# A change to a kernel

A Trainium2 kernel in raw Bass. Each change is traced through the code before it is run; then its result is given, and at the end why.

## The inputs

From the reference program:

~~~python
kernel_name = 'mk_xattn_ffn_d1_seqx_r8_5beb38'
~~~

The reference program's inputs, by name, type and shape:

~~~text
x: float32 [4, 256, 512]
ctx_1024: float32 [4, 64, 128]
mask_SxS2_ff0: float32 [256, 64]
L0_ffn_w1: float32 [1792, 512]
L0_ffn_w1_scale: float32 [14, 4]
L0_ffn_w3: float32 [1792, 512]
L0_ffn_w3_scale: float32 [14, 4]
L0_ffn_w2: float32 [512, 1792]
L0_ffn_w2_scale: float32 [4, 14]
~~~

## The kernel

This version passes the check below. Parts that the changes do not touch are left out, as marked.

~~~python
from contextlib import ExitStack
import numpy as np
import concourse.bass as bass
from concourse import mybir
F32 = mybir.dt.float32
F32R = mybir.dt.float32r
ALU = mybir.AluOpType
ACT = mybir.ActivationFunctionType
AX = mybir.AxisListType
P = 128
B, S, T, D, INTER = 4, 256, 64, 512, 1792
OCTS = D // P
GROUPS = 8
HALVES = T // 32
TB = S // 32
BLOCK = 2 * S
TILE = 128
CHUNKS = INTER // P
STEPS = B * CHUNKS
SLOTS = 3 * CHUNKS
EPS = 1e-5
SCALE = 0.25
RING = 9
H_BUFS = 3
LAG = 2
RAW = 2
ATTS = 4
def chunk_of(n):
    return n % CHUNKS if n // CHUNKS % 2 == 0 else CHUNKS - 1 - n % CHUNKS
def plan_loads():
    loads, of_step, held = [], [], {}
    for n in range(STEPS):
        c = chunk_of(n)
        if c not in held:
            if len(held) < RING:
                slot, free = len(held), None
            else:
                after = [chunk_of(m) for m in range(n, STEPS)]
                last = {k: max(m for m in range(n) if chunk_of(m) == k) for k in held}
                out = max(held, key=lambda k: (after.index(k) if k in after else STEPS, -last[k]))
                slot, free = loads[held.pop(out)][1], last[out]
            held[c] = len(loads)
            loads.append((c, slot, free))
        of_step.append(held[c])
    return loads, of_step
LOADS, LOAD_OF = plan_loads()
EARLY = 6
LATER = CHUNKS - RING
def piece_slots():
    at = {}
    for m in range(EARLY, 3 * CHUNKS):
        at.setdefault((m - EARLY) * (SLOTS - 4) // (3 * CHUNKS - EARLY), []).append(divmod(m, 3))
    for k in range(CHUNKS, len(LOADS)):
        p, j = 1 + (k - CHUNKS) // LATER, (k - CHUNKS) % LATER
        for kind in range(3):
            at.setdefault(SLOTS * p + 3 * (3 + 2 * j) + 2 * kind, []).append((k, kind))
    return at
PIECES = piece_slots()
ROUNDED_BY_ACT = (0,)
def nt(b, which, j):
    return 4 * b + 2 * which + j
OCTET_AT = {OCTS * b + o: [6 + 6 * o, SLOTS + 1 + 7 * o, 2 * SLOTS + 1 + 7 * o][b - 1] for b in range(1, B) for o in range(OCTS)}
SCORE = {at: q for q, at in OCTET_AT.items()}
SHIFT = {at + 3: q for q, at in OCTET_AT.items()}
VALUE = {at + 5: q for q, at in OCTET_AT.items()}
NORM_AT = {(1, 0): (0, 4), (1, 1): (32, 37), (2, 0): (34, 40), (2, 1): (SLOTS + 30, SLOTS + 35),
           (3, 0): (SLOTS + 32, SLOTS + 38), (3, 1): (2 * SLOTS + 30, 2 * SLOTS + 35)}
TURN = {turn: norm for norm, (turn, back) in NORM_AT.items()}
BACK = {back: norm for norm, (turn, back) in NORM_AT.items()}
def build(nc, xq, xr, kd, vd, mask, sel, scales, w1, w3, w2, out):
    with ExitStack() as ctx:
        def sb(name, shape, dt=F32):
            return ctx.enter_context(nc.sbuf_tensor(name, shape, dt))
        def sem(name):
            return ctx.enter_context(nc.semaphore(name))
        xs = sb("xs", [P, OCTS, B * S])
        kt = sb("kt", [P, B, GROUPS * HALVES, 32])
        vp = sb("vp", [P, B, OCTS, 32])
        mask_split = sb("mask_split", [P, S], F32R)
        sel_p = sb("sel_p", [P, 2, HALVES, 32], F32R)
        ident = sb("ident", [P, P])
        pick = sb("pick", [P, 4, 2])
        pick_top = sb("pick_top", [P, 8])
        rowsel = sb("rowsel", [P, 4, 2, T], F32R)
        ones_p = sb("ones_p", [P, 2, 16])
        nhalf = sb("nhalf", [P, 2])
        norms = 4 * B
        stat6 = sb("stat6", [P, norms, 6])
        mv = sb("mv", [P, norms, 2])
        ve = sb("ve", [P, norms])
        root = sb("root", [P, norms])
        newton = sb("newton", [P, norms, 2])
        rstd = sb("rstd", [P, norms])
        x_tok = sb("x_tok", [P, 2, D])
        xn = sb("xn", [P, OCTS, S])
        xn_hi = sb("xn_hi", [P, 2, OCTS, S], F32R)
        xn_lo = sb("xn_lo", [P, 2, OCTS, S], F32R)
        max2 = sb("max2", [P, 2, 32])
        maxs = sb("maxs", [P, 3, 32])
        max_rows = sb("max_rows", [P, 2, S], F32R)
        tops = sb("tops", [P, 2, 4, 4, 8])
        e = sb("e", [P, 3, 4, S])
        mask_raw = e[:, 1, 0, :]
        sel_raw = e[:, 1, 2:4, :].rearrange("p r s -> p (r s)")[:, 0:(HALVES + 1) * P].rearrange("p (h x) -> p h x", x=P)
        sums_t = sb("sums_t", [P, TB, 2, 16])
        inv = sb("inv", [P, 2 * TB, 2])
        rows = sb("rows", [P, S])
        att = sb("att", [P, ATTS, S])
        scl = sb("scl", [P, CHUNKS, 3, OCTS])
        w_raw = sb("w_raw", [P, 3, RAW, OCTS, P])
        w_hi = sb("w_hi", [P, RING, 3, OCTS, P], F32R)
        w_lo = sb("w_lo", [P, RING, 3, OCTS, P], F32R)
        top_sel = e[:, 2, 0:2, :].rearrange("p r s -> p (r s)").rearrange("p (z t) -> p z t", t=T)
        top_rows = e[:, 2, 2, :]
# ... lines 115 to 120 left out
        s_ps = ctx.enter_context(nc.psum_tensor("s_ps", [P, 4, BLOCK], F32))
        f_ps = ctx.enter_context(nc.psum_tensor("f_ps", [P, 4, BLOCK], F32))
# ... lines 123 to 144 left out
        ln_rstd = sem("ln_rstd")
        ln_norm = sem("ln_norm")
        x_back = sem("x_back")
        xn_done = sem("xn_done")
        xn_hi_done = sem("xn_hi_done")
        xn_lo_done = sem("xn_lo_done")
        xs_read = sem("xs_read")
        tok_done = sem("tok_done")
        top_max = sem("top_max")
        top_turned = sem("top_turned")
        rows_done = sem("rows_done")
        s_done = sem("s_done")
        m_done = sem("m_done")
        sh_done = sem("sh_done")
        e_done = sem("e_done")
        v_done = sem("v_done")
        a_done = sem("a_done")
        r_done = sem("r_done")
        wd_done = [sem(f"wd_done{kind}") for kind in range(3)]
        w_hi_done = [sem(f"w_hi_done{kind}") for kind in range(3)]
        w_lo_done = [sem(f"w_lo_done{kind}") for kind in range(3)]
        g_done = sem("g_done")
        u_done = sem("u_done")
        y_done = sem("y_done")
        th_done = sem("th_done")
        tg_done = sem("tg_done")
        h_done = sem("h_done")
        h_hi_done = sem("h_hi_done")
        h_lo_done = sem("h_lo_done")
        y_taken = sem("y_taken")
        FOURS = [s_ps, f_ps]
        def half_exp(j, i):
            return FOURS[j][:, :, i * S:(i + 1) * S], e[:, (2 * j + i) % 3, :, :]
        def half_out(j):
            return [s_ps[:, 2 - 2 * j + k, :] for k in range(2)]
        def t_bank(b, which, j):
            if (b, which) == (0, 0):
                return f_ps[:, 2 + j, :]
            return s_ps[:, 2 + j, :] if which == 0 or b == 0 else s_ps[:, j, :]
        def tokens(b, j):
            return slice(b * S + j * TILE, b * S + (j + 1) * TILE)
        def key_rows(b, r, w):
            row = 32 * r + 16 * w
            return kt[row:row + 16, b, :, :], kd[b].rearrange("(w r d) x (q t) -> w r d x q t", w=2, r=4, q=4)[w, r, :, :, r, :]
        block = ctx.enter_context(nc.Block())
        @block.sync
        def _(sp):
            def load_x(b):
                for j in range(2):
                    sp.dma_start(xs[:, :, tokens(b, j)], xr[b, :, :, j * TILE:(j + 1) * TILE]).then_inc(in_x[2 * b + j], 16)
            def load_keys(b, row_tiles):
                for r in row_tiles:
                    for w in range(2):
                        dst, src = key_rows(b, r, w)
                        sp.dma_start(dst, src).then_inc(in_k[b], 16)
            def load_values(b):
                groups = vd[b].rearrange("p (o w h) c -> p o w h c", w=2, h=2)
                for w in range(2):
                    for half in range(HALVES):
                        row = 64 * w + 32 * half
                        sp.dma_start(vp[row:row + 32, b, :, :], groups[0:32, :, w, half, 0:32]).then_inc(in_v[b], 16)
            def load_weights(k):
                for kind in range(3):
                    if k >= RAW:
                        sp.wait_ge(w_lo_done[kind], k - RAW + 1)
                    sp.dma_start(w_raw[:, kind, k % RAW, :, :], [w1, w3, w2][kind][LOADS[k][0], :, :, :])\
                      .then_inc(in_w[kind][k % RAW], 16)
            def store(b):
                for half in range(2):
                    sp.wait_ge(y_taken, 2 * b + half + 1)
                    sp.dma_start(out[b // 2, :, 2 * half:2 * half + 2, b % 2 * S:b % 2 * S + S],
                                 xs[:, 2 * half:2 * half + 2, b * S:(b + 1) * S]).then_inc(out_done, 16)
            sp.dma_start(sel_raw[:, HALVES, :], sel[:, HALVES, :]).then_inc(in_ident, 16)
            load_x(0)
            load_keys(0, range(2))
            sp.dma_start(scl[:, :, :, :], scales).then_inc(in_scl, 16)
            load_weights(0)
            load_values(0)
            load_weights(1)
            load_x(1)
            load_keys(1, range(4))
            load_values(1)
            for k in range(2, len(LOADS)):
                load_weights(k)
                if k in (4, 9):
                    load_x((k + 1) // 5 + 1)
                if k in (5, 10):
                    load_keys(k // 5 + 1, range(0, 2))
                if k in (6, 11):
                    load_keys(k // 5 + 1, range(2, 4))
                if k in (7, 12):
                    load_values(k // 5 + 1)
                if k >= CHUNKS and (k - CHUNKS) % LATER == RAW - 1:
                    store((k - CHUNKS) // LATER)
            store(B - 1)
            sp.wait_ge(out_done, 16 * 2 * B)
        @block.tensor
        def _(pe):
            def warm(count):
                for _ in range(count):
                    pe.matmul(s_ps[:, 0, :], zeros[:, 0:P], zeros[:, :], start=True, stop=True)
            def turn(b, which, j):
                if which == 0:
                    pe.wait_ge(in_x[2 * b + j], 16)
                    if b >= 2:
                        pe.wait_ge(a_done, OCTS * b)
                else:
                    pe.wait_ge(r_done, OCTS * (b + 1))
                dst = t_bank(b, which, j)
                for o in range(OCTS):
                    last = pe.transpose(dst[:, o * P:(o + 1) * P], xs[:, o, tokens(b, j)], ident[:, :])
                last.then_inc(x_turned, 1)
            def back(b, which, j):
                k = nt(b, which, j)
                pe.wait_ge(ln_norm, k + 1)
                dst = t_bank(b, which, j)
                for o in range(OCTS):
                    last = pe.transpose(dst[:, o * P:(o + 1) * P], x_tok[:, k % 2, o * P:(o + 1) * P], ident[:, :])
                last.then_inc(x_back, 1)
            select = sel_p[:, :, :, :].rearrange("p w h t -> p (w h t)")
            def keys(b, o, r):
                return kt[32 * r:32 * r + 32, b, 4 * o:4 * o + 4, :].rearrange("p x t -> p (x t)")
            def token_masks(j, banks):
                for dst in banks:
                    pe.matmul(dst.rearrange("p (o x) -> p o x", o=OCTS), mask_split[:, j * TILE:(j + 1) * TILE],
                              select.unsqueeze(1).broadcast_to([P, OCTS, P]), start=True, stop=False, skip_group_check=True)
            def token_scores(j):
                pe.wait_ge(xn_done, j + 1)
                banks = [s_ps, f_ps][j]
                for o in range(OCTS):
                    for r in range(4):
                        last = pe.matmul(banks[:, r, o * P:(o + 1) * P], xn[32 * r:32 * r + 32, o, j * TILE:(j + 1) * TILE],
                                         keys(0, o, r), start=False, stop=(o == OCTS - 1), skip_group_check=True)
                last.then_inc(tok_done, 1)
            def half_scores(j):
                banks = FOURS[j]
                at = slice(j * TILE, (j + 1) * TILE)
                pe.wait_ge(top_max, j + 1)
                pe.transpose(banks[:, 3, 0:P], tops[:, j, :, :, :].rearrange("p r k z -> p (r k z)"), ident[:, :]).then_inc(top_turned, 1)
                for r in range(4):
                    if r == 3:
# ... lines 286 to 288 left out
                for o in range(OCTS):
                    for r in range(4):
                        last = pe.matmul(banks[:, r, o * TILE:(o + 1) * TILE], keys(0, o, r), xn[32 * r:32 * r + 32, o, at],
                                         start=False, stop=False, skip_group_check=True)
                last.then_inc(s_done, 2)
            def half_shift(j):
                if j == 0:
                    pe.wait_ge(sel_done, 1)
                at = slice(j * TILE, (j + 1) * TILE)
                for o in range(OCTS):
                    for r in range(4):
                        row = slice(32 * r, 32 * r + 32)
                        last = pe.matmul(FOURS[j][:, r, o * TILE:(o + 1) * TILE],
                                         top_sel[row, 2 * o:2 * o + 2, :].rearrange("p w t -> p (w t)"), top_rows[row, at],
                                         start=False, stop=True, skip_group_check=True)
                last.then_inc(sh_done, 2)
            def half_values(j, i):
                if (j, i) == (0, 0):
                    pe.wait_ge(in_v[0], 16 * 4)
                pe.wait_ge(e_done, 2 if j == 0 else 3 + i)
                weights = half_exp(j, i)[1]
                values, sums = [dst[:, i * S:(i + 1) * S] for dst in half_out(j)]
                for o in range(2):
                    for r in range(4):
                        pe.matmul(values[32 * r:32 * r + 32, o * TILE:(o + 1) * TILE], vp[:, 0, 2 * i + o, :],
                                  weights[:, r, o * TILE:(o + 1) * TILE], start=True, stop=True, skip_group_check=True)
                for r in range(4):
                    last = pe.matmul(sums[32 * r:32 * r + 32, :], ones_p[:, :, :].rearrange("p w d -> p (w d)"), weights[:, r, :],
                                     start=True, stop=True, skip_group_check=True)
                last.then_inc(v_done, 1)
            def sum_turn_input(j):
                pe.wait_ge(a_done, 2)
                for o in range(OCTS):
                    last = pe.matmul(t_bank(0, 1, j)[:, o * P:(o + 1) * P], xs[:, o, tokens(0, j)], ident[:, :],
                                     start=(o == 0), stop=False, skip_group_check=True)
                last.then_inc(xs_read, 1)
            def sum_turn_attention(j):
                pe.wait_ge(a_done, 2 * j + 2)
                for o in range(OCTS):
                    last = pe.matmul(t_bank(0, 1, j)[:, o * P:(o + 1) * P], att[:, o, j * TILE:(j + 1) * TILE], ident[:, :],
                                     start=False, stop=(o == OCTS - 1), skip_group_check=True)
                last.then_inc(x_turned, 1)
            def scores(q):
                b, o = divmod(q, OCTS)
                if o == 0:
                    pe.wait_ge(xn_done, 2 * (b + 1))
                    pe.wait_ge(in_k[b], 16 * 8)
                for r in range(4):
                    if r == 3:
                        pe.wait_ge(a_done, q)
                    pe.matmul(s_ps[:, r, 0:S], select, mask_split[:, :], start=True, stop=False, skip_group_check=True)
                for r in range(4):
                    last = pe.matmul(s_ps[:, r, 0:S], keys(b, o, r), xn[32 * r:32 * r + 32, o, :], start=False, stop=False,
                                     skip_group_check=True)
                last.then_inc(s_done, 1)
            def shift(q):
                pe.wait_ge(m_done, q - OCTS + 1)
                if q == OCTS:
                    pe.wait_ge(sel_done, 2)
                for r in range(4):
                    last = pe.matmul(s_ps[:, r, 0:S], rowsel[:, r, :, :].rearrange("p w t -> p (w t)"), max_rows[:, q % 2, :],
                                     start=False, stop=True, skip_group_check=True)
                last.then_inc(sh_done, 1)
            def values(q):
                b, o = divmod(q, OCTS)
                if o == 0:
                    pe.wait_ge(in_v[b], 16 * 4)
                pe.wait_ge(e_done, q + 1)
                dst = s_ps[:, 3, :]
                for r in range(4):
                    pe.matmul(dst[32 * r:32 * r + 32, 0:S], vp[:, b, o, :], e[:, q % 3, r, :], start=True, stop=True)
                for r in range(4):
                    last = pe.matmul(dst[32 * r:32 * r + 32, S:2 * S], ones_p[:, :, :].rearrange("p w d -> p (w d)"),
                                     e[:, q % 3, r, :], start=True, stop=True)
                last.then_inc(v_done, 1)
            def attention(slot):
                if slot in VALUE:
                    values(VALUE[slot])
                if slot in SCORE:
                    scores(SCORE[slot])
                if slot in SHIFT:
                    shift(SHIFT[slot])
                for j in range(2):
                    if slot in TURN:
                        turn(*TURN[slot], j)
                    if slot in BACK:
                        back(*BACK[slot], j)
            def hidden_half(n, kind):
                b, k = n // CHUNKS, LOAD_OF[n]
                ring = LOADS[k][1]
                if kind == 0 and n % CHUNKS == 0:
                    pe.wait_ge(xn_hi_done, 2 * (b + 1))
                    pe.wait_ge(xn_lo_done, 2 * (b + 1))
                if n == 0:
                    pe.wait_ge(a_done, OCTS)
                pe.wait_ge(w_hi_done[kind], k + 1)
                pe.wait_ge(w_lo_done[kind], k + 1)
                if n > 0:
                    pe.wait_ge([tg_done, h_done][kind], n)
                dst = [g_ps, u_ps][kind][:, 0:S]
                for o in range(OCTS):
                    pe.matmul(dst, w_hi[:, ring, kind, o, :], xn_hi[:, b % 2, o, :], start=(o == 0), stop=False)
                    pe.matmul(dst, w_lo[:, ring, kind, o, :], xn_hi[:, b % 2, o, :], start=False, stop=False)
                    last = pe.matmul(dst, w_hi[:, ring, kind, o, :], xn_lo[:, b % 2, o, :], start=False, stop=(o == OCTS - 1))
                last.then_inc([g_done, u_done][kind], 1)
            def output_step(n):
                b, k = n // CHUNKS, LOAD_OF[n]
                ring = LOADS[k][1]
                if n % CHUNKS == 0 and n > 0:
                    pe.wait_ge(y_taken, 2 * b)
                pe.wait_ge(w_hi_done[2], k + 1)
                pe.wait_ge(w_lo_done[2], k + 1)
                pe.wait_ge(h_hi_done, n + 1)
                pe.wait_ge(h_lo_done, n + 1)
                hi, lo = h_hi[:, n % H_BUFS, :], h_lo[:, n % H_BUFS, :]
                for o in range(OCTS):
# ... lines 405 to 410 left out
                    if o % 2 == 1:
                        last.then_inc(y_done, 1)
            def step(n):
                hidden_half(n, 0)
                if n < STEPS - CHUNKS:
                    attention(3 * n)
                hidden_half(n, 1)
                if n < STEPS - CHUNKS:
                    attention(3 * n + 1)
                if n >= LAG:
                    output_step(n - LAG)
                if n < STEPS - CHUNKS:
                    attention(3 * n + 2)
# ... lines 424 to 460 left out
        def _(dve):
            links = [0]
            def after(ins):
                links[0] += 1
                ins.then_inc(dve_link, 1)
                return links[0]
            def link(ins):
                dve.wait_ge(dve_link, after(ins))
            def statistics(b, which, j):
                k = nt(b, which, j)
                dve.wait_ge(x_turned, k + 1)
                link(dve.bn_stats(stat6[:, k, :], t_bank(b, which, j)))
                if b > 0:
                    dve.bn_aggr(mv[:, k, :], stat6[:, k, :]).then_inc(ln_stat, 1)
                else:
                    link(dve.bn_aggr(mv[:, k, :], stat6[:, k, :]))
                    dve.tensor_scalar(ve[:, k:k + 1], mv[:, k, 1:2], EPS, None, ALU.add).then_inc(ln_stat, 1)
            def newton_of(k):
                dve.wait_ge(ln_stat, k + 1)
                dve.wait_ge(ln_root, k // 2 + 1)
                v, y, t, z = ve[:, k:k + 1], root[:, k:k + 1], newton[:, k, 0:1], newton[:, k, 1:2]
                link(dve.tensor_scalar(t, y, y, v, ALU.mult, ALU.mult))
                link(dve.tensor_scalar(z, t, -0.5, 1.5, ALU.mult, ALU.add))
                dve.tensor_scalar(rstd[:, k:k + 1], z, y, None, ALU.mult).then_inc(ln_rstd, 1)
            def normalise(b, which, j):
                k = nt(b, which, j)
                dve.wait_ge(ln_stat, k + 1)
                dve.wait_ge(ln_rstd, k + 1)
                if k >= 2:
                    dve.wait_ge(x_back, k - 1)
                dve.tensor_scalar(x_tok[:, k % 2, :], t_bank(b, which, j), mv[:, k, 0:1], rstd[:, k:k + 1],
                                  ALU.subtract, ALU.mult).then_inc(ln_norm, 1)
            def low_half(b, j):
                dve.wait_ge(xn_hi_done, 2 * b + j + 1)
                at = (slice(None), b % 2, slice(None), slice(j * TILE, (j + 1) * TILE))
                dve.tensor_tensor(xn_lo[at], t_bank(b, 1, j).rearrange("p (o t) -> p o t", o=OCTS), xn_hi[at].bitcast(F32),
                                  ALU.subtract).then_inc(xn_lo_done, 1)
            def token_maxima(j):
                dve.wait_ge(tok_done, j + 1)
                dve.tensor_reduce(tops[:, j, :, 0, :], FOURS[j][:, :, :].rearrange("p r (z t) -> p r z t", t=T), AX.X,
                                  ALU.max).then_inc(top_max, 1)
            def half_weigh(j):
                values, sums = half_out(j)
                blocks = xn[:, 2 * j:2 * j + 2, :].rearrange("p o s -> p (o s)").rearrange("p (a c) -> p a c", c=32)
                inverse = x_tok[:, j, :]
                dve.wait_ge(v_done, 2 * j + 2)
                link(dve.transpose(blocks, sums.rearrange("p (a c) -> p a c", c=32)))
                link(dve.reciprocal(inv[:, :, :], blocks.rearrange("p a (w d) -> p a w d", w=2)[:, :, :, 0]))
                link(dve.transpose(inverse.rearrange("p (a w d) -> p a w d", w=2, d=16),
                                   inv[:, :, :].unsqueeze(3).broadcast_to([P, 2 * TB, 2, 16])))
                dve.tensor_tensor(att[:, :, j * TILE:(j + 1) * TILE], values.rearrange("p (o t) -> p o t", o=OCTS),
                                  inverse.rearrange("p (o t) -> p o t", o=OCTS), ALU.mult).then_inc(a_done, 2)
            def maxima(q):
                dve.wait_ge(s_done, q + 1)
# ... lines 515 to 521 left out
                with nc.allow_low_precision(reason="the low half of the maximum, after its rounded high half"):
                    link(dve.tensor_reduce(maxs[:, 2, :].bitcast(F32R), maxs[:, 0:2, :].rearrange("p k x -> p x k"), AX.X, ALU.add,
                                           negate=True))
                dve.wait_ge(a_done, q)
                parts = maxs[:, 1:3, :].rearrange("p k x -> p x k").unsqueeze(3)
                link(dve.transpose(rows[:, :].rearrange("p (x k c) -> p x k c", k=2, c=4), parts.broadcast_to([P, 32, 2, 4])))
                dve.wait_ge(sh_done, q - 1)
                dve.tensor_reduce(max_rows[:, q % 2, :], rows[:, :].unsqueeze(2), AX.X, ALU.max).then_inc(m_done, 1)
                dve.wait_ge(m_done, q - OCTS + 1)
            def weigh(q):
                src = s_ps[:, 3, :]
                dve.wait_ge(v_done, q + 1)
                link(dve.transpose(sums_t[:, :, :, :].rearrange("p a w d -> p a (w d)"),
                                   src[:, S:2 * S].rearrange("p (a c) -> p a c", c=32)))
                link(dve.reciprocal(inv[:, 0:TB, :], sums_t[:, :, :, 0]))
                dve.wait_ge(a_done, q)
                link(dve.transpose(rows[:, :].rearrange("p (a w d) -> p a w d", w=2, d=16),
                                   inv[:, 0:TB, :].unsqueeze(3).broadcast_to([P, TB, 2, 16])))
                dve.wait_ge(r_done, max(q - ATTS + 1, OCTS))
                dve.tensor_tensor(att[:, q % ATTS, :], src[:, 0:S], rows[:, :], ALU.mult).then_inc(a_done, 1)
            def gate(n):
                dve.wait_ge(th_done, n + 1)
                dve.scalar_tensor_tensor(out=tg[:, :], in0=th[:, :], scalar=1.0, in1=g_ps[:, 0:S], op0=ALU.add,
                                         op1=ALU.mult).then_inc(tg_done, 1)
            def hidden(n):
                dve.wait_ge(u_done, n + 1)
                dve.wait_ge(tg_done, n + 1)
                if n >= 2:
                    dve.wait_ge(h_lo_done, n - 1)
                dve.tensor_tensor(h[:, n % 2, :], tg[:, :], u_ps[:, 0:S], ALU.mult).then_inc(h_done, 1)
            def output(b):
                dve.wait_ge(r_done, OCTS * (b + 1))
                for half in range(2):
                    dve.wait_ge(y_done, 2 * CHUNKS * b + 2 * (CHUNKS - 1) + half + 1)
                    stream = xs[:, 2 * half:2 * half + 2, b * S:(b + 1) * S]
                    dve.tensor_tensor(stream, y_ps[:, half, :].rearrange("p (o t) -> p o t", o=2), stream,
                                      ALU.add).then_inc(y_taken, 1)
            def round_weights(k, kind):
                c, slot, free = LOADS[k]
                dve.wait_ge(wd_done[kind], OCTS * (k + 1))
                if free is not None:
                    dve.wait_ge([g_done, u_done, y_done][kind], [1, 1, 2][kind] * (free + 1))
                dve.tensor_reduce(w_hi[:, slot, kind, :, :], w_raw[:, kind, k % RAW, :, :].unsqueeze(3), AX.X,
                                  ALU.max).then_inc(w_hi_done[kind], 1)
            def attention(slot):
                if slot - 1 in VALUE:
                    weigh(VALUE[slot - 1])
                if slot - 1 in SCORE:
                    maxima(SCORE[slot - 1])
                for j in range(2):
                    if slot - 1 in TURN:
                        statistics(*TURN[slot - 1], j)
                    if slot + 1 in BACK:
                        normalise(*BACK[slot + 1], j)
                    if slot - 1 in BACK and BACK[slot - 1][1] == 1:
                        low_half(BACK[slot - 1][0], j)
            def step(n):
                for third in range(3):
                    if third == 1:
                        gate(n)
                    if third == 2:
                        hidden(n)
                    if third == 0 and n % CHUNKS == LAG and n > CHUNKS:
                        output(n // CHUNKS - 1)
                    if n < STEPS - CHUNKS:
                        attention(3 * n + third)
                    for k, kind in PIECES.get(3 * n + third - 1, []):
                        if kind not in ROUNDED_BY_ACT:
                            round_weights(k, kind)
            dve.wait_ge(in_ident, 16)
            dve.tensor_reduce(ident[:, :], sel_raw[:, HALVES, :].unsqueeze(2), AX.X, ALU.max, negate=True).then_inc(ident_done, 1)
            dve.tensor_reduce(pick_top[:, :], sel_raw[:, HALVES, :].rearrange("p (r k z) -> p z r k", r=4, k=4)[:, :, :, 0], AX.X,
                              ALU.add).then_inc(pick_done, 1)
            dve.tensor_reduce(pick[:, :, :], sel_raw[:, HALVES, :].rearrange("p (w x k c) -> p x w k c", w=2, x=8, k=2)[:, 0:4, :, :, 0],
                              AX.X, ALU.add, negate=True).then_inc(pick_done, 1)
            statistics(0, 0, 0)
            statistics(0, 0, 1)
# ... lines 599 to 617 left out
        def _(act):
            def first_half(b, j):
                act.wait_ge(x_back, nt(b, 0, j) + 1)
                if b >= 1:
                    act.wait_ge(s_done, OCTS * b)
                act.activation(xn[:, :, j * TILE:(j + 1) * TILE], t_bank(b, 0, j).rearrange("p (o t) -> p o t", o=OCTS),
                               ACT.Copy).then_inc(xn_done, 1)
            def high_half(b, j):
                act.wait_ge(x_back, nt(b, 1, j) + 1)
                if b >= 2:
                    act.wait_ge(u_done, CHUNKS * (b - 1))
                act.activation(xn_hi[:, b % 2, :, j * TILE:(j + 1) * TILE],
                               t_bank(b, 1, j).rearrange("p (o t) -> p o t", o=OCTS), ACT.Copy).then_inc(xn_hi_done, 1)
            def exponent(q):
                act.wait_ge(sh_done, q + 1)
                act.wait_ge(v_done, q - 2)
                act.activation(e[:, q % 3, :, :], s_ps[:, :, 0:S], ACT.Exp, scale=SCALE).then_inc(e_done, 1)
            def half_exponent(j, i):
                act.wait_ge(sh_done, 2 * j + 2)
                if (j, i) == (1, 1):
                    act.wait_ge(v_done, 1)
                src, dst = half_exp(j, i)
                act.activation(dst, src, ACT.Exp, scale=SCALE).then_inc(e_done, 1)
            def maximum_rows(j):
                act.wait_ge(top_turned, j + 1)
                act.activation(top_rows[:, j * TILE:(j + 1) * TILE], FOURS[j][:, 3, 0:P], ACT.Copy).then_inc(rows_done, 1)
            def early(k, kind):
                dequantise(k, kind)
                round_weights(k, kind)
            def dequantise(k, kind):
                raw = w_raw[:, kind, k % RAW, :, :]
                act.wait_ge(in_w[kind][k % RAW], 16 * (k // RAW + 1))
                if kind == 2 and k == 0:
                    act.wait_ge(scl_done, 1)
                for o in range(OCTS):
                    act.activation(raw[:, o, :], raw[:, o, :], ACT.Copy, scale=scl[:, LOADS[k][0], kind, o:o + 1]).then_inc(wd_done[kind], 1)
            def round_weights(k, kind):
                c, slot, free = LOADS[k]
                act.wait_ge(wd_done[kind], OCTS * (k + 1))
                if free is not None:
                    act.wait_ge([g_done, u_done, y_done][kind], [1, 1, 2][kind] * (free + 1))
                act.activation(w_hi[:, slot, kind, :, :], w_raw[:, kind, k % RAW, :, :], ACT.Copy).then_inc(w_hi_done[kind], 1)
            def attention(slot):
                for j in range(2):
                    if slot - 1 in BACK:
                        b, which = BACK[slot - 1]
                        if which == 0:
                            first_half(b, j)
                        else:
                            high_half(b, j)
                if slot - 1 in SHIFT:
                    exponent(SHIFT[slot - 1])
            def step(n):
                for third in range(3):
                    if third == 1:
                        act.wait_ge(g_done, n + 1)
                        act.activation(th[:, :], g_ps[:, 0:S], ACT.Tanh, scale=0.5).then_inc(th_done, 1)
                    if n < STEPS - CHUNKS:
                        attention(3 * n + third)
                    for k, kind in PIECES.get(3 * n + third, []):
                        dequantise(k, kind)
                        if kind in ROUNDED_BY_ACT:
                            round_weights(k, kind)
                    if third == 0 and n > 0:
                        act.wait_ge(h_done, n)
                        act.activation(h_hi[:, (n - 1) % H_BUFS, :], h[:, (n - 1) % 2, :], ACT.Copy).then_inc(h_hi_done, 1)
            act.dma_start(mask_raw[:, :], mask).then_inc(in_mask, 16)
            act.dma_start(sel_raw[:, 0:HALVES, 0:2 * 32], sel[:, 0:HALVES, 0:2 * 32]).then_inc(in_sel, 16)
            act.wait_ge(in_mask, 16)
            act.activation(mask_split[:, :], mask_raw[:, :], ACT.Copy).then_inc(const_act, 1)
            act.wait_ge(in_sel, 16)
            act.activation(sel_p[:, :, :, :], sel_raw[:, 0:HALVES, 0:2 * 32].rearrange("p h (w t) -> p w h t", w=2),
                           ACT.Copy).then_inc(const_act, 1)
            for r in range(2, 4):
                for w in range(2):
                    dst, src = key_rows(0, r, w)
                    act.dma_start(dst, src).then_inc(in_k[0], 16)
            first_half(0, 0)
            first_half(0, 1)
            act.wait_ge(in_scl, 16)
            early(0, 0)
            maximum_rows(0)
            early(0, 1)
            maximum_rows(1)
            for j in range(2):
                for i in range(2):
                    half_exponent(j, i)
            early(0, 2)
            for kind in range(3):
                early(1, kind)
            high_half(0, 0)
            high_half(0, 1)
            for n in range(STEPS):
                step(n)
            act.wait_ge(h_done, STEPS)
            act.activation(h_hi[:, (STEPS - 1) % H_BUFS, :], h[:, (STEPS - 1) % 2, :], ACT.Copy).then_inc(h_hi_done, 1)
        @block.gpsimd
        def _(pool):
            links = [0]
            def link(ins):
                links[0] += 1
                ins.then_inc(pool_link, 1)
                pool.wait_ge(pool_link, links[0])
            def root_of(k):
                pool.wait_ge(ln_stat, k + 1)
                v, y, t, z = ve[:, k:k + 1], root[:, k:k + 1], newton[:, k, 0:1], newton[:, k, 1:2]
                if k % 2 == 0:
                    pool.tensor_tensor(y, v, nhalf[:, 0:1], ALU.pow).then_inc(ln_root, 1)
                else:
                    link(pool.tensor_tensor(y, v, nhalf[:, 0:1], ALU.pow))
                    link(pool.tensor_scalar(t, y, y, v, ALU.mult, ALU.mult))
                    link(pool.tensor_scalar(z, t, -0.5, 1.5, ALU.mult, ALU.add))
                    pool.wait_ge(ln_rstd, k)
                    pool.tensor_tensor(rstd[:, k:k + 1], y, z, ALU.mult).then_inc(ln_rstd, 1)
            def roots_of(b, which):
                k = nt(b, which, 0)
                pool.wait_ge(ln_stat, k + 2)
                v, y, t, z = ve[:, k:k + 2], root[:, k:k + 2], newton[:, k:k + 2, 0], newton[:, k:k + 2, 1]
                link(pool.tensor_scalar(v, mv[:, k:k + 2, 1], EPS, None, ALU.add))
                link(pool.tensor_tensor(y, v, nhalf[:, :], ALU.pow))
                link(pool.tensor_tensor(t, y, y, ALU.mult))
                link(pool.tensor_tensor(z, t, v, ALU.mult))
                link(pool.tensor_scalar(t, z, -0.5, 1.5, ALU.mult, ALU.add))
                pool.tensor_tensor(rstd[:, k:k + 2], y, t, ALU.mult).then_inc(ln_rstd, 2)
            def add_attention(q):
                b, o = divmod(q, OCTS)
                pool.wait_ge(a_done, q + 1)
                if o == 0:
                    pool.wait_ge(in_x[2 * b], 16)
                    pool.wait_ge(in_x[2 * b + 1], 16)
                    pool.wait_ge(x_turned, nt(b, 0, 1) + 1)
                stream = xs[:, o, b * S:(b + 1) * S]
                pool.tensor_tensor(stream, stream, att[:, q % ATTS, :], ALU.add).then_inc(r_done, 1)
            def half_add(j):
                pool.wait_ge(a_done, 2 * j + 2)
                pool.wait_ge(in_x[j], 16)
                pool.wait_ge(x_turned, j + 1)
                pool.wait_ge(xs_read, j + 1)
                stream = xs[:, :, tokens(0, j)]
                pool.tensor_tensor(stream, stream, att[:, :, j * TILE:(j + 1) * TILE], ALU.add).then_inc(r_done, 2)
            def low(k, kind):
                slot = LOADS[k][1]
                pool.wait_ge(w_hi_done[kind], k + 1)
                pool.tensor_tensor(w_lo[:, slot, kind, :, :], w_raw[:, kind, k % RAW, :, :], w_hi[:, slot, kind, :, :].bitcast(F32),
                                   ALU.subtract).then_inc(w_lo_done[kind], 1)
            def attention(slot):
                if slot - 1 in TURN:
                    roots_of(*TURN[slot - 1])
                if slot - 2 in VALUE:
                    add_attention(VALUE[slot - 2])
            def low_hidden(n):
                pool.wait_ge(h_hi_done, n + 1)
                if n >= H_BUFS:
                    pool.wait_ge(y_done, 2 * (n - H_BUFS + 1))
                pool.tensor_tensor(h_lo[:, n % H_BUFS, :], h[:, n % 2, :], h_hi[:, n % H_BUFS, :].bitcast(F32),
                                   ALU.subtract).then_inc(h_lo_done, 1)
            def step(n):
                for third in range(3):
                    if third == 1 and n > 0:
                        low_hidden(n - 1)
                    if n < STEPS - CHUNKS:
                        attention(3 * n + third)
                    for k, kind in PIECES.get(3 * n + third - 2, []):
                        low(k, kind)
            pool.memset(zeros[:, :], 0.0).then_inc(const_pool, 1)
            pool.memset(nhalf[:, :], -0.5).then_inc(const_pool, 1)
            pool.memset(max2[:, :, :], 0.0).then_inc(const_pool, 1)
            pool.wait_ge(const_pool, 3)
            pool.memset(tops[:, :, :, :, :], 0.0).then_inc(const_pool, 1)
            pool.memset(ones_p[0:64, 0, :], 1.0).then_inc(const_pool, 1)
            pool.memset(ones_p[0:64, 1, :], 0.0).then_inc(const_pool, 1)
            pool.wait_ge(const_pool, 6)
            pool.memset(ones_p[64:128, 0, :], 0.0).then_inc(const_pool, 1)
            pool.memset(ones_p[64:128, 1, :], 1.0).then_inc(const_pool, 1)
            pool.wait_ge(const_pool, 8)
            pool.wait_ge(pick_done, 1)
            pool.tensor_copy(top_sel, pick_top[:, :].unsqueeze(2).broadcast_to([P, 8, T])).then_inc(sel_done, 1)
            pool.wait_ge(sel_done, 1)
            pool.wait_ge(const_act, 1)
            pool.tensor_tensor(mask_split[T:P, :], mask_raw[T:P, :], mask_split[T:P, :].bitcast(F32), ALU.subtract).then_inc(mask_done, 1)
            pool.wait_ge(mask_done, 1)
            for k in range(2):
                root_of(k)
            pool.wait_ge(pick_done, 2)
            pool.tensor_copy(rowsel[:, :, :, :], pick[:, :, :].unsqueeze(3).broadcast_to([P, 4, 2, T])).then_inc(sel_done, 1)
            pool.wait_ge(in_scl, 16)
            pool.tensor_scalar(scl[:, :, 2, :], scl[:, :, 2, :], 0.5, None, ALU.mult).then_inc(scl_done, 1)
            for kind in range(3):
                low(0, kind)
            low(1, 0)
            root_of(2)
            root_of(3)
            half_add(0)
            low(1, 1)
            half_add(1)
            low(1, 2)
            for n in range(STEPS):
                step(n)
            low_hidden(STEPS - 1)
def kernel(x, ctx_1024, mask_SxS2_ff0, L0_ffn_w1, L0_ffn_w1_scale, L0_ffn_w3, L0_ffn_w3_scale,
           L0_ffn_w2, L0_ffn_w2_scale):
    import concourse.bacc as bacc
    from concourse.bass_utils import run_bass_kernel_spmd
    x6 = np.asarray(x).reshape(B, S, OCTS, 2, 4, 16)
    c = np.asarray(ctx_1024).reshape(B, HALVES, 32, GROUPS, 16)
    kd = np.zeros((B, 2, 4, 16, GROUPS // 2, 2, HALVES, 4, 32), np.float32)
    vd = np.zeros((B, 4, 32, GROUPS // 2, 2, HALVES, 4, 2, 16), np.float32)
    ck = c.transpose(0, 4, 3, 1, 2).reshape(B, 16, GROUPS // 2, 2, HALVES, 32)
# ... lines 826 to 832 left out
    for t in range(T):
        sel[:, t, t // 32, :, t % 32] = 1.0 / SCALE
    for row in range(P):
        sel[row // T, row % T, HALVES, row // 32, row % 32] = -1.0
    def up_weights(w):
        w = np.asarray(w).reshape(CHUNKS, P, OCTS, 2, 4, 16)
        return w.transpose(0, 4, 3, 5, 2, 1).reshape(CHUNKS, P, OCTS, P)
# ... lines 840 to 856 left out
    args = {name: nc.dram_tensor(f"{name}_dram", a.shape, F32, kind="ExternalInput").ap()
            for name, a in arrays.items()}
    args["out"] = nc.dram_tensor("out_dram", (2, P, OCTS, BLOCK), F32, kind="ExternalOutput").ap()
# ... lines 860 to 864 left out
~~~

## The check

Each version is built for the chip and then run in the instruction-level simulator with its race detector on. The run must end, and the outputs must be finite and agree with the reference within bounds. A version can fail by a data race, a semaphore race, a deadlock, NaN or inf, wrong values, a read of memory that it has not written, or a refusal by the build. The simulator fills memory that was never written with NaN and refuses most reads of bytes that still belong to an earlier tile.

## Change 1, to the kernel above

~~~diff
--- before.py
+++ after.py
@@ -44,7 +44,7 @@
         of_step.append(held[c])
     return loads, of_step
 LOADS, LOAD_OF = plan_loads()
-EARLY = 6
+EARLY = 12
 LATER = CHUNKS - RING
 def piece_slots():
     at = {}
@@ -60,6 +60,7 @@
 def nt(b, which, j):
     return 4 * b + 2 * which + j
 OCTET_AT = {OCTS * b + o: [6 + 6 * o, SLOTS + 1 + 7 * o, 2 * SLOTS + 1 + 7 * o][b - 1] for b in range(1, B) for o in range(OCTS)}
+MASKED = [q for q in OCTET_AT if q >= 2 * OCTS and q % OCTS]
 SCORE = {at: q for q, at in OCTET_AT.items()}
 SHIFT = {at + 3: q for q, at in OCTET_AT.items()}
 VALUE = {at + 5: q for q, at in OCTET_AT.items()}
@@ -67,6 +68,8 @@
            (3, 0): (SLOTS + 32, SLOTS + 38), (3, 1): (2 * SLOTS + 30, 2 * SLOTS + 35)}
 TURN = {turn: norm for norm, (turn, back) in NORM_AT.items()}
 BACK = {back: norm for norm, (turn, back) in NORM_AT.items()}
+def masked(q):
+    return q in MASKED
 def build(nc, xq, xr, kd, vd, mask, sel, scales, w1, w3, w2, out):
     with ExitStack() as ctx:
         def sb(name, shape, dt=F32):
@@ -99,6 +102,7 @@
         maxs = sb("maxs", [P, 3, 32])
         max_rows = sb("max_rows", [P, 2, S], F32R)
         tops = sb("tops", [P, 2, 4, 4, 8])
+        mask_sums = tops[:, :, :, :, :].rearrange("p j r k z -> p (j r k z)")
         e = sb("e", [P, 3, 4, S])
         mask_raw = e[:, 1, 0, :]
         sel_raw = e[:, 1, 2:4, :].rearrange("p r s -> p (r s)")[:, 0:(HALVES + 1) * P].rearrange("p (h x) -> p h x", x=P)
@@ -154,9 +158,11 @@
         top_turned = sem("top_turned")
         rows_done = sem("rows_done")
         s_done = sem("s_done")
+        masks_in = sem("masks_in")
         m_done = sem("m_done")
         sh_done = sem("sh_done")
         e_done = sem("e_done")
+        mask_scaled = sem("mask_scaled")
         v_done = sem("v_done")
         a_done = sem("a_done")
         r_done = sem("r_done")
@@ -219,21 +225,19 @@
             load_keys(0, range(2))
             sp.dma_start(scl[:, :, :, :], scales).then_inc(in_scl, 16)
             load_weights(0)
+            load_weights(1)
             load_values(0)
-            load_weights(1)
             load_x(1)
-            load_keys(1, range(4))
-            load_values(1)
             for k in range(2, len(LOADS)):
                 load_weights(k)
-                if k in (4, 9):
-                    load_x((k + 1) // 5 + 1)
-                if k in (5, 10):
-                    load_keys(k // 5 + 1, range(0, 2))
-                if k in (6, 11):
-                    load_keys(k // 5 + 1, range(2, 4))
-                if k in (7, 12):
-                    load_values(k // 5 + 1)
+                if k in (5, 9):
+                    load_x((k + 3) // 4)
+                if k in (2, 6, 10):
+                    load_keys((k + 2) // 4, range(0, 2))
+                if k in (3, 7, 11):
+                    load_keys((k + 1) // 4, range(2, 4))
+                if k in (3, 8, 12):
+                    load_values((k + 1) // 4 if k == 3 else k // 4)
                 if k >= CHUNKS and (k - CHUNKS) % LATER == RAW - 1:
                     store((k - CHUNKS) // LATER)
             store(B - 1)
@@ -333,11 +337,14 @@
                 if o == 0:
                     pe.wait_ge(xn_done, 2 * (b + 1))
                     pe.wait_ge(in_k[b], 16 * 8)
+                if not masked(q):
+                    for r in range(4):
+                        if r == 3:
+                            pe.wait_ge(a_done, q)
+                        pe.matmul(s_ps[:, r, 0:S], select, mask_split[:, :], start=True, stop=False, skip_group_check=True)
                 for r in range(4):
-                    if r == 3:
-                        pe.wait_ge(a_done, q)
-                    pe.matmul(s_ps[:, r, 0:S], select, mask_split[:, :], start=True, stop=False, skip_group_check=True)
-                for r in range(4):
+                    if masked(q) and r in (0, 3):
+                        pe.wait_ge(masks_in, 2 * MASKED.index(q) + 1 + (r == 3))
                     last = pe.matmul(s_ps[:, r, 0:S], keys(b, o, r), xn[32 * r:32 * r + 32, o, :], start=False, stop=False,
                                      skip_group_check=True)
                 last.then_inc(s_done, 1)
@@ -356,10 +363,10 @@
                 pe.wait_ge(e_done, q + 1)
                 dst = s_ps[:, 3, :]
                 for r in range(4):
-                    pe.matmul(dst[32 * r:32 * r + 32, 0:S], vp[:, b, o, :], e[:, q % 3, r, :], start=True, stop=True)
+                    pe.matmul(dst[32 * r:32 * r + 32, S:2 * S], ones_p[:, :, :].rearrange("p w d -> p (w d)"),
+                              e[:, q % 3, r, :], start=True, stop=True)
                 for r in range(4):
-                    last = pe.matmul(dst[32 * r:32 * r + 32, S:2 * S], ones_p[:, :, :].rearrange("p w d -> p (w d)"),
-                                     e[:, q % 3, r, :], start=True, stop=True)
+                    last = pe.matmul(dst[32 * r:32 * r + 32, 0:S], vp[:, b, o, :], e[:, q % 3, r, :], start=True, stop=True)
                 last.then_inc(v_done, 1)
             def attention(slot):
                 if slot in VALUE:
@@ -641,9 +648,15 @@
             def maximum_rows(j):
                 act.wait_ge(top_turned, j + 1)
                 act.activation(top_rows[:, j * TILE:(j + 1) * TILE], FOURS[j][:, 3, 0:P], ACT.Copy).then_inc(rows_done, 1)
-            def early(k, kind):
-                dequantise(k, kind)
-                round_weights(k, kind)
+            def early(*pieces):
+                for m in pieces:
+                    dequantise(*divmod(m, 3))
+            def masks_of(q):
+                act.wait_ge(e_done, q)
+                act.activation(s_ps[:, 0:3, 0:S], mask_sums.unsqueeze(1).broadcast_to([P, 3, S]), ACT.Copy).then_inc(masks_in, 1)
+            def last_mask_of(q):
+                act.wait_ge(a_done, q)
+                act.activation(s_ps[:, 3, 0:S], mask_sums, ACT.Copy).then_inc(masks_in, 1)
             def dequantise(k, kind):
                 raw = w_raw[:, kind, k % RAW, :, :]
                 act.wait_ge(in_w[kind][k % RAW], 16 * (k // RAW + 1))
@@ -667,6 +680,10 @@
                             high_half(b, j)
                 if slot - 1 in SHIFT:
                     exponent(SHIFT[slot - 1])
+                if slot - 2 in SHIFT and masked(SHIFT[slot - 2] + 1):
+                    masks_of(SHIFT[slot - 2] + 1)
+                if slot in SCORE and masked(SCORE[slot]):
+                    last_mask_of(SCORE[slot])
             def step(n):
                 for third in range(3):
                     if third == 1:
@@ -695,18 +712,21 @@
             first_half(0, 0)
             first_half(0, 1)
             act.wait_ge(in_scl, 16)
-            early(0, 0)
+            early(0, 1)
             maximum_rows(0)
-            early(0, 1)
+            early(2)
             maximum_rows(1)
-            for j in range(2):
-                for i in range(2):
-                    half_exponent(j, i)
-            early(0, 2)
-            for kind in range(3):
-                early(1, kind)
+            act.activation(mask_sums, mask_raw[:, :], ACT.Copy, scale=1.0 / SCALE).then_inc(mask_scaled, 1)
+            act.wait_ge(mask_scaled, 1)
+            half_exponent(0, 0)
+            half_exponent(0, 1)
+            early(3, 4)
+            half_exponent(1, 0)
+            half_exponent(1, 1)
+            early(5, 6, 7, 8, 9, 10)
             high_half(0, 0)
             high_half(0, 1)
+            early(11)
             for n in range(STEPS):
                 step(n)
             act.wait_ge(h_done, STEPS)
@@ -760,6 +780,11 @@
                 pool.wait_ge(w_hi_done[kind], k + 1)
                 pool.tensor_tensor(w_lo[:, slot, kind, :, :], w_raw[:, kind, k % RAW, :, :], w_hi[:, slot, kind, :, :].bitcast(F32),
                                    ALU.subtract).then_inc(w_lo_done[kind], 1)
+            def early(m):
+                k, kind = divmod(m, 3)
+                pool.wait_ge(wd_done[kind], OCTS * (k + 1))
+                pool.tensor_copy(w_hi[:, LOADS[k][1], kind, :, :], w_raw[:, kind, k % RAW, :, :]).then_inc(w_hi_done[kind], 1)
+                low(k, kind)
             def attention(slot):
                 if slot - 1 in TURN:
                     roots_of(*TURN[slot - 1])
@@ -802,15 +827,14 @@
             pool.tensor_copy(rowsel[:, :, :, :], pick[:, :, :].unsqueeze(3).broadcast_to([P, 4, 2, T])).then_inc(sel_done, 1)
             pool.wait_ge(in_scl, 16)
             pool.tensor_scalar(scl[:, :, 2, :], scl[:, :, 2, :], 0.5, None, ALU.mult).then_inc(scl_done, 1)
-            for kind in range(3):
-                low(0, kind)
-            low(1, 0)
+            for m in range(8):
+                early(m)
             root_of(2)
             root_of(3)
+            for m in range(8, EARLY):
+                early(m)
             half_add(0)
-            low(1, 1)
             half_add(1)
-            low(1, 2)
             for n in range(STEPS):
                 step(n)
             low_hidden(STEPS - 1)
~~~

### Trace

1. The diff, hunk by hunk.
- `EARLY` goes 6 to 12, so `PIECES` starts at m=12 (k=4).
- New `MASKED`, `masked(q)`: q=9,10,11,13,14,15.
- `mask_sums` is a view of `tops`.
- New semaphores `masks_in`, `mask_scaled`.
- SP load order: weights, keys, values and x.
- `scores`: masked octets skip the mask matmuls and wait on `masks_in`.
- `values`: the sums half (S:2S) is now issued before the values half (0:S).
- ACT: `early` only dequantises; new `masks_of`, `last_mask_of`; new prologue order.
- Pool: new `early(m)` copies `w_hi`, increments `w_hi_done`, then runs `low`. It is called for m=0..11 around `root_of(2)`, `root_of(3)` and before `half_add`.

2. SP loads. `load_x((k+3)//4)` at 5, 9 gives 2, 3. Keys at 2, 6, 10 and 3, 7, 11 give batches 1, 2, 3, with eight DMAs for each `in_k[b]`. Values at 3, 8, 12 give 1, 2, 3. Every batch is loaded once. `load_weights(2)` waits `w_lo_done[kind]` >= 1 and `load_weights(3)` waits 2, both supplied by Pool's early pieces.

3. `mask_sums` size and ownership. `tops` holds 2·4·4·8 = 256 = S floats per partition. Its last reader is the PE transpose that increments `top_turned`; `maximum_rows(1)` waits `top_turned` >= 2 before ACT writes `mask_sums`, so the overwrite is safe. The source `mask_raw` is e[:,1,0]; `half_exponent(0, 1)` overwrites e[:,1], and `act.wait_ge(mask_scaled, 1)` comes before it. Pool reads rows T:P of `mask_raw` as a second copy of the mask, consistent with `mask_sums` row p being mask row p % 64 times 4, as the selection matmul gives with `1.0 / SCALE`.

4. Does accumulating onto an ACT write work? The Trainium skill's PSUM page says ACT writes leave `has_written` alone, so bits must be set already.
- Banks 0 to 2: the previous octet's score and shift matmuls left columns 0:S set. Between octets 8 and 11 (slots 43 to 69) and 12 to 15 (85 to 111) no entry of `NORM_AT` falls: 72, 74, 77, 80, 114, 119 lie outside.
- Bank 3: a start=True matmul clears the bank in its quadrant, so the last one must write 0:S. The swapped order in `values` does that in all four quadrants.
The seeds are accumulated properly.

5. Order of the seeds. For q=9, `masks_of` runs at slot SHIFT(8)+2 = 48 and `last_mask_of` at 50. Each increments `masks_in` on ACT, in that order; PE waits 1 at r=0 and 2 at r=3. `masks_of` waits `e_done` >= 9, after `exponent(8)` read the banks; `values(8)` uses only bank 3. `last_mask_of` waits `a_done` >= 9, after `weigh(8)` read bank 3. DVE reaches `weigh(8)` at slot 49, whose `gate(16)` needs the tanh that ACT issues in step 16 third 1, before slot 50. No cycle here.

6. Prologue deadlock? Pool's `early(0..7)` needs ACT pieces 0 to 7. ACT issues pieces 6 and 7 after `half_exponent(1, 1)` but before `high_half`, which is what depends on `root_of(2)`. Piece 2 waits `scl_done`, incremented by Pool before `early(0)`. Piece 11 follows `high_half`, and Pool waits for it only after `root_of(3)`. Piece 6 needs load 2, hence `low(0,0)`, which is Pool piece 0. The printed chain closes without a cycle.

7. Who increments `w_hi_done[kind]` now, and in what order? Formerly ACT rounded the early k=0,1 of every kind. ACT also rounded all later kind-0 pieces; for kinds 1 and 2, DVE's round at k=2 followed ACT's dequantise, issued after ACT's early rounds. Now Pool increments for k=0..3, and ACT (kind 0) or DVE (kinds 1, 2) increments from k=4.

Question: is Pool's increment for k=3, kind 0 (m=9) ordered before ACT's for k=4, kind 0 (m=12)?
- `PIECES` puts m=12 at (12-12)·38//30 = slot 0, so ACT does it in step 0 third 0, right after `early(11)`.
- `dequantise(4, 0)` waits `in_w[0][0]` >= 48. The load behind it waits `w_lo_done[0]` >= 4-2+1 = 3, which is Pool's `low(2, 0)`, m=6, not m=9.
- `round_weights(4, 0)` on ACT waits `wd_done[0]` >= 20, all ACT's own increments; slot 4 of the ring has `free` None, so nothing more.
- ACT's preceding `high_half(0, 1)` reaches back to Pool's `root_of(3)`, which precedes `early(8)`. It says nothing about `early(8)` or `early(9)`.

So after `root_of(3)`, Pool's m=9 copy and ACT's m=12 rounding run with no order between them.

8. Does a wait depend on it? Yes: `low(3, 0)` waits `pool.wait_ge(w_hi_done[kind], k + 1)`, value 4. Pool's copies for k=0,1,2 give 3. The fourth may be Pool's own k=3 copy or ACT's k=4 rounding. In the second case `low(3, 0)` can start while the copy into `w_hi` ring slot 3 is incomplete.

9. The same for kinds 1 and 2. m=13 (4,1) is at slot 1; DVE rounds it at slot 2 after `wd_done[1]` >= 20 and after `u_done` >= 1. Neither requires Pool's `early(10)`, k=3 kind 1. m=14 has (14-12)·38//30 = 2, DVE rounds at slot 3, and `hidden(n)` asks for `h_lo_done` only from n=2, so `early(11)` is not forced first either. By contrast `root_of` uses `pool.wait_ge(ln_rstd, k)` precisely where two engines share `ln_rstd`; no such wait exists here.

10. Timing. After `root_of(3)`, Pool has two copies and one subtraction before the m=9 increment, while ACT must first go through normalise, transposes, two `high_half` and several activations. The intended order is therefore likely in a given run, and values would probably be right. The order is not enforced by any wait, however, and a detector working on ordering does not rely on durations.

11. Left out: parts of `half_scores`, `maxima`, `output_step`, `hidden_half`. They do not contain ACT's or Pool's prologue, so they do not gate m=12 against m=9 through any printed wait.

12. Weighing. The PSUM seeding, loads and prologue progress close. The fault met first is `w_hi_done`, incremented by Pool and by ACT or DVE without order, with `low(3, 0)`'s wait for 4 satisfiable by either. A semaphore race is forecast; a data race on `w_hi` slot 3 is its consequence and ranks after it.

Verdict before the run: it fails with a semaphore race (chance of passing: 17 in 100).

### Result

The version failed with a semaphore race.

~~~text
SemaphoreRace: Activation (I-4638) increments semaphore 162:w_hi_done0 from 4 to 5 and is not ordered after Pool (I-5479)'s wait for it >= 4, which can be met by Pool (I-5477) (incremented it to 4) and also by this update: on hardware the wait may pass after either.
~~~

## Trying a fix

Steps 7 to 9 found this fault: Activation's I-4638, the k=4 rounding, lifts `w_hi_done0` from 4 to 5 unordered after Pool's I-5477 copy and I-5479 wait. Both rounding engines need a wait for Pool's four increments before k=4; kinds 1 and 2 on DVE share the slip.

~~~diff
--- before.py
+++ after.py
@@ -567,4 +567,6 @@
                 c, slot, free = LOADS[k]
                 dve.wait_ge(wd_done[kind], OCTS * (k + 1))
+                if k == EARLY // 3:
+                    dve.wait_ge(w_hi_done[kind], k)
                 if free is not None:
                     dve.wait_ge([g_done, u_done, y_done][kind], [1, 1, 2][kind] * (free + 1))
@@ -668,4 +670,6 @@
                 c, slot, free = LOADS[k]
                 act.wait_ge(wd_done[kind], OCTS * (k + 1))
+                if k == EARLY // 3:
+                    act.wait_ge(w_hi_done[kind], k)
                 if free is not None:
                     act.wait_ge([g_done, u_done, y_done][kind], [1, 1, 2][kind] * (free + 1))
~~~

Only Pool can supply the first four increments of each `w_hi_done`, so the new wait for 4 places every k=4 rounding after all that Pool's and PE's waits for 4 count. The new risk is a deadlock, but Pool's `early(9)` to `early(11)` need only ACT pieces issued before step 0, and DVE has already finished the normalisation that ACT's `high_half` needs. A fault hidden behind this message, in the mask seeding or in left-out lines, remains the larger risk. Chance of passing: 83 in 100.

The patched version passed the check.

The run confirms that with both waits in place the check passes; the patched version was not run on a chip. The patch cures the fault. In exchange, the k=4 roundings, and what ACT and DVE issue behind them, can no longer overlap Pool's k=3 copy of the same kind. The try's claim that DVE has already finished the normalisation that `high_half` needs rests on the end of the DVE prologue, which is left out. "kinds 1 and 2 on DVE share the slip" holds for kind 1 only: `normalise(1, 0, 0)` already orders kind 2, so the wait is spare there. No run tested the DVE hunk alone.

## Why change 1 failed

The rule follows from the message: an increment that a wait did not count, but that could also meet it, must be ordered after that wait, or after the increments that it counted. The patch takes the second way. Before the change, program order on ACT and DVE's wait on `wd_done` gave that order.

Harm on a chip is unclear: the count can be met early, but copy and subtraction use the same Q7 cores on the same partitions, and PE also waits on `w_lo_done`.

The trace in hindsight. Steps 7 and 8 decided it. Step 9 is false for kind 2: DVE's slot 3 runs `normalise(1, 0, 0)` before it rounds m=14, and the wait there for `ln_rstd` at 5 is met only by Pool's `roots_of(1, 0)`, which Pool issues after `early(11)`. Step 11's list is wrong too: `hidden_half` is printed whole, and the left-out lines after PE's `step` and at the end of the DVE prologue are not named. The result settles the doubt in step 10: likely timing does not satisfy the detector. Step 9's twin for kind 1 is not in the message; it rests partly on the end of the DVE prologue, which is left out, and the patched version adds a DVE wait for it. Step 3's "mask row p % 64" leans on array preparation that is left out. The data race in step 12 was not reported; the patched version removes its premise.

To carry over. When a change moves some increments of a counting semaphore to another engine, check at each handover that the new engine's first increment is ordered after the old engine's last increment, as in the passing kernel and the patched version, or after the wait that counts it.
